# A change to a kernel

A Trainium2 kernel in raw Bass. Each change is traced through the code before it is run; then its result is given, and at the end why.

## The inputs

From the reference program:

~~~python
kernel_name = 'mk_flamingo_gated_d2_seqx_r4_2cfd16'
~~~

The reference program's inputs, by name, type and shape:

~~~text
x: float32 [4, 512, 512]
ctx_1024: float32 [4, 512, 256]
g_xattn: float32 [2]
g_ffn: float32 [2]
L0_xattn_Wq: float32 [128, 256]
L0_xattn_bq: float32 [128]
L0_xattn_Wk: float32 [128, 256]
L0_xattn_bk: float32 [128]
L0_ffn_Wg: float32 [8, 512, 512]
L0_ffn_Wu: float32 [8, 512, 512]
L0_ffn_Wd: float32 [8, 512, 512]
L0_ffn_Ga: float32 [2, 512, 64]
L0_ffn_Gb: float32 [2, 64, 512]
L0_ffn_Ua: float32 [2, 512, 64]
L0_ffn_Ub: float32 [2, 64, 512]
L0_ffn_Da: float32 [2, 512, 64]
L0_ffn_Db: float32 [2, 64, 512]
L0_ffn_Wr: float32 [512, 8]
L0_ffn_temperature: float32 [1]
L1_xattn_Wq: float32 [512, 512]
L1_xattn_bq: float32 [512]
L1_xattn_Wk: float32 [256, 512]
L1_xattn_bk: float32 [512]
L1_xattn_Wv: float32 [256, 512]
L1_xattn_bv: float32 [512]
L1_xattn_Wkv_dca: float32 [256, 1024]
L1_xattn_bkv_dca: float32 [1024]
L1_xattn_qn_w: float32 [32]
L1_xattn_qn_b: float32 [32]
L1_xattn_kn_w: float32 [32]
L1_xattn_kn_b: float32 [32]
L1_xattn_kn_dca_w: float32 [32]
L1_xattn_kn_dca_b: float32 [32]
L1_xattn_Wo: float32 [512, 512]
L1_xattn_bo: float32 [512]
L1_ffn_rms_weight: float32 [512]
L1_ffn_router_w: float32 [512, 8]
L1_ffn_w_gate: float32 [8, 512, 256]
L1_ffn_w_up: float32 [8, 512, 256]
L1_ffn_w_down: float32 [8, 256, 512]
L1_ffn_sw_gate: float32 [512, 256]
L1_ffn_sw_up: float32 [512, 256]
L1_ffn_sw_down: float32 [256, 512]
~~~

## The kernel

This version passes the check below. Parts that the changes do not touch are left out, as marked.

~~~python
import concourse.bass as bass
from concourse import mybir
from contextlib import ExitStack
LOWER = 0.5 - 0.28768207245178085
CENTER = 0.36787944117144233
class Queue:
    def __init__(self, name):
        self.name, self.items, self.count = name, [], 0
    def op(self, fn, *waits, inc=True):
        self.items.append((fn, waits, (self.name, 1) if inc else None))
        self.count += inc
        return (self.name, self.count)
    def replay(self, eng, sems):
        seen = {}
        for fn, waits, inc in self.items:
            for name, value in waits:
                if value > seen.get(name, 0):
                    eng.wait_ge(sems[name], value)
                    seen[name] = value
            ins = fn(eng) if fn else None
            if inc:
                ins.then_inc(sems[inc[0]], inc[1])
class Turns:
    def __init__(self, places):
        self.places, self.at, self.free, self.held = places, 0, [()] * len(places), [False] * len(places)
    def take(self):
        i = next(j % len(self.places) for j in range(self.at, self.at + len(self.places))
                 if not self.held[j % len(self.places)])
        self.at = i + 1
        self.held[i] = True
        return i, self.places[i], self.free[i]
    def release(self, i, *tokens):
        self.free[i], self.held[i] = tokens, False
def flamingo(nc, a, out):
    f32, f32r = mybir.dt.float32, mybir.dt.float32r
    ALU, ACT, X_ = mybir.AluOpType, mybir.ActivationFunctionType, mybir.AxisListType.X
    P = 128
    SCALE = 32.0 ** -0.5
    pe, act, dve, pool, sp = (Queue(n) for n in ("pe", "act", "dve", "pool", "sp"))
    streams = {}
    def dma(dst, src, stream, *waits):
        sp.items.append((lambda e: e.dma_start(dst, src), waits, (stream, 16)))
        streams[stream] = streams.get(stream, 0) + 16
        return (stream, streams[stream])
    keep = ExitStack()
    def tensors(stack):
        return lambda name, shape, dt=f32: stack.enter_context(nc.sbuf_tensor(name, shape, dt))
    sb = tensors(keep)
    PS = keep.enter_context(nc.psum_tensor("PS", [P, 8, 512], f32))
    X = sb("X", [P, 16, 512])
    ident = sb("ident", [P, P])
    TG = sb("TG", [P, 4])
    graw = sb("graw", [P, 4])
    tinv = sb("tinv", [P, 2])
    RANK = sb("RANK", [P, 8])
    mhalf = sb("mhalf", [P, 64])
    WT = sb("WT", [P, 16, 8])
    st = sb("st", [P, 16, 6])
    mv = sb("mv", [P, 16, 2])
    vv = sb("vv", [P, 64])
    yy = sb("yy", [P, 64])
    tt_ = sb("tt_", [P, 64])
    rw, rs = [], []
    def barrier():
        for q in (pe, act, dve, pool, sp):
            q.items.append((None, tuple((o.name, o.count) for o in (pe, act, dve, pool) if o is not q), None))
    dma(graw[:, :], a["g"], "ld_c")
    cl = dma(tinv[:, 0:1], a["temp"], "ld_c")
    t = pool.op(lambda e: e.memset(ident[:, :], 0.0))
    t_id = pool.op(lambda e: e.affine_select(out=ident[:, :], in_=ident[:, :], compare_op=ALU.not_equal, fill=1.0,
                                             base=0, pattern=[[-1, P]], channel_multiplier=1), t)
    t_mh = pool.op(lambda e: e.memset(mhalf[:, :], -0.5))
    for i in range(8):
        t_rank = dve.op(lambda e, i=i: e.memset(RANK[:, i:i + 1], 8.0 - i))
    t_tg = act.op(lambda e: e.activation(TG[:, :], graw[:, :], ACT.Tanh), cl)
    t_ti = dve.op(lambda e: e.reciprocal(tinv[:, 1:2], tinv[:, 0:1]), cl)
    dve.items.append((None, (t_tg,), None))
    factors = Turns(list(range(4)))
    def rsqrt(var, eps, n, *waits, q=pool):
        i, _, free = factors.take()
        v, y, w = (x[:, 16 * i:16 * i + n] for x in (vv, yy, tt_))
        t = q.op(lambda e: e.tensor_scalar(v, var, eps, None, ALU.add), *waits)
        t = q.op(lambda e: e.tensor_tensor(y, v, mhalf[:, 0:n], ALU.pow), t, *free)
        t = q.op(lambda e: e.tensor_tensor(w, y, y, ALU.mult), t)
        t = q.op(lambda e: e.tensor_tensor(w, w, v, ALU.mult), t)
        t = q.op(lambda e: e.tensor_scalar(w, w, -0.5, 1.5, ALU.mult, ALU.add), t)
        return i, y, q.op(lambda e: e.tensor_tensor(y, y, w, ALU.mult), t)
    def rsqrt_of(src, scale, eps, n, q, t):
        i, _, free = factors.take()
        v, y, w = (x[:, 16 * i:16 * i + n] for x in (vv, yy, tt_))
        t = dve.op(lambda e: e.tensor_scalar(v, src, scale, eps, ALU.mult, ALU.add), t, *free)
        t = pool.op(lambda e: e.tensor_tensor(y, v, mhalf[:, 0:n], ALU.pow), t)
        if q is dve:
            for _ in range(2):
                yield
        t = q.op(lambda e: e.tensor_tensor(w, y, y, ALU.mult), t)
        t = q.op(lambda e: e.tensor_tensor(w, w, v, ALU.mult), t)
        t = q.op(lambda e: e.tensor_scalar(w, w, -0.5, 1.5, ALU.mult, ALU.add), t)
        return i, y, q.op(lambda e: e.tensor_tensor(y, y, w, ALU.mult), t)
    def row_stats(ts, *waits):
        for i in ts:
            s = dve.op(lambda e, i=i: e.bn_stats(st[:, i, :], X[:, i, :]), *waits)
        for i in ts:
            s = dve.op(lambda e, i=i: e.bn_aggr(mv[:, i, :], st[:, i, :]), s)
        return s
    def transpose4(src, banks, *waits):
        i, bank, free = banks.take()
        def fn(e):
            for c in range(4):
                last = e.transpose(PS[:, bank, c * P:(c + 1) * P], src(c), ident[:, :])
            return last
        return i, bank, pe.op(fn, *waits, *free)
    def mm3(e, out_, a_, b_, start, stop):
        e.matmul(out_, a_[0], b_[0], start=start, stop=False)
        e.matmul(out_, a_[0], b_[1], start=False, stop=False)
        return e.matmul(out_, a_[1], b_[0], start=False, stop=stop)
    def both(pair, *index):
        return tuple(x[index] for x in pair)
    def pair_of(sb, name, shape):
        return tuple(sb(name + h, shape, f32r) for h in "hl")
    ALL = slice(None)
    def split(dst, src, q, *waits):
        th = act.op(lambda e: e.activation(dst[0], src, ACT.Copy), *waits)
        return th, q.op(lambda e: e.tensor_tensor(dst[1], src, dst[0].bitcast(f32), ALU.subtract), th)
    def row_tools(sb, tag, NW, wide):
        WK_ = [sb(f"wrk{tag}{i}", [P, 512]) for i in range(NW)]
        gsum = [sb(f"gsum{tag}{i}", [P, 4, 16]) for i in range(4)]
        rows, stats = Turns(WK_), Turns(gsum)
        def head_norm(src, t, dst, *free, wide=wide):
            s3 = src[:, :].rearrange("p (h d) -> p h d", d=32)
            gi, gs, gfree = stats.take()
            def b32(v):
                return v.unsqueeze(2).to_broadcast([P, 16, 32])
            t = dve.op(lambda e: e.tensor_reduce(gs[:, 0, :], s3, axis=X_, op=ALU.add), t, *gfree)
            t = dve.op(lambda e: e.tensor_scalar(gs[:, 1, :], gs[:, 0, :], 1.0 / 32, None, ALU.mult), t)
            t = wide.op(lambda e: e.tensor_tensor(s3, s3, b32(gs[:, 1, :]), ALU.subtract), t)
            yield
            if wide is pool:
                yield
            i, sq, fr = rows.take()
# ... lines 141 to 144 left out
            rows.release(i, t)
            iq, y, t = yield from rsqrt_of(gs[:, 2, :], 1.0 / 32, 1e-6, 16, wide, t)
            if wide is pool:
                yield
            t = wide.op(lambda e: e.tensor_tensor(dst.rearrange("p (h d) -> p h d", d=32), s3, b32(y), ALU.mult),
                       t, *free)
            stats.release(gi, t)
            factors.release(iq, t)
            return t
        return rows, head_norm
    def rounds(*gens):
        gens = list(gens)
        while gens:
            gens = [g for g in gens if next(g, "done") != "done"]
    Kd = nc.dram_tensor("Kd", (4, 4, 2, P, 512), f32, kind="Internal").ap()
    Vd = nc.dram_tensor("Vd", (4, 512, 512), f32, kind="Internal").ap()
# ... lines 161 to 163 left out
    sb = tensors(ph)
    wqT, wkT = pair_of(sb, "wqT", [P, 2, P]), pair_of(sb, "wkT", [P, 2, P])
    bqk = sb("bqk", [P, 2])
    CT = [sb("CTa", [P, 2, 512])] * 2
    qT = [pair_of(sb, "qTa", [P, 512])] * 2
    kT = [pair_of(sb, "kTa", [P, 512])] * 2
    CY = [pair_of(sb, f"CY{i}", [P, 2, 768]) for i in range(2)]
    AT = [sb(f"ATa{i}", [P, 4, 512]) for i in range(2)]
    ATT = pair_of(sb, "ATTa", [P, 4, 512])
    XN = [sb(f"XNa{i}", [P, 512]) for i in range(2)]
    XT = pair_of(sb, "XTa", [P, 4, 512])
# ... lines 175 to 179 left out
    def load_ct(b):
        for c in range(2):
            ct_loaded[b] = dma(CT[0][:, c, :], a["ctxT"][b, c * P:(c + 1) * P, :], "ld_ct", *used_ct[0])
    def split_ct(b):
        s_ = b % 2
        for lo, to, n in ((0, 0, 512), (384, 512, 112), (496, 752, 16)):
            th, tl = split(both(CY[s_], ALL, ALL, slice(to, to + n)), CT[0][:, :, lo:lo + n], dve, ct_loaded[b],
                           *cy_used[s_], *cy_free[s_], *t_zero)
        used_ct[0] = (tl,)
        cy_ready[b] = (th, tl)
        if b < 3:
            load_ct(b + 1)
# ... lines 192 to 210 left out
    for c in CY:
        for x in c:
            t_zero.append(pool.op(lambda e, x=x: e.memset(x[:, :, 624:752].bitcast(f32), 0.0)))
    split_ct(0)
    w_free = []
# ... lines 216 to 219 left out
    def stats():
        for g in range(4):
            for i in range(4 * g, 4 * g + 4):
                t = row_stats([i], xl[i | 3])
                if i % 2:
                    yield
            sl = slice(4 * g, 4 * g + 4)
            i, y, r = rsqrt(mv[:, sl, 1], 1e-5, 4, t, t_mh)
            r = pool.op(lambda e, y=y, sl=sl: e.tensor_scalar(rstd0[:, sl], y, 1.0, None, ALU.mult), r)
            factors.release(i, r)
            r = pool.op(lambda e, sl=sl: e.tensor_tensor(nmr[:, sl], mv[:, sl, 0], rstd0[:, sl], ALU.mult), r)
            first[g] = pool.op(lambda e, sl=sl: e.tensor_scalar(nmr[:, sl], nmr[:, sl], -1.0, None, ALU.mult), r)
            yield
    def l0_front(b):
        s_, made = b % 2, []
        for j, (w, dst) in enumerate(((wqT, qT[s_]), (wkT, kT[s_]))):
            i, bank, free = banks.take()
            def fn(e, w=w, bank=bank):
                for c in range(2):
                    last = mm3(e, PS[:, bank, :], both(w, ALL, c), both(CY[s_], ALL, c, slice(0, 512)), c == 0, c == 1)
                return last
            made.append((i, bank, pe.op(fn, *w_split, *cy_ready[b], *free)))
# ... lines 242 to 253 left out
        for m in range(6):
# ... lines 255 to 260 left out
            if 1 <= m < 5:
# ... lines 262 to 264 left out
                t = dve.op(lambda e, k=k, bank=bank: e.tensor_reduce(
                    mx[:, 0, k:k + 1], PS[:, bank, :], axis=X_, op=ALU.max), t)
                t = dve.op(lambda e, k=k: e.tensor_scalar(mx[:, 1, k:k + 1], mx[:, 0, k:k + 1], -1.0, None, ALU.mult), t)
                done[n] = act.op(lambda e, k=k, n=n, bank=bank: e.activation(
                    AT[s_][:, n, :], PS[:, bank, :], ACT.Exp, bias=mx[:, 1, k:k + 1],
                    accum_out=sm[:, 0, k:k + 1]), t, *used_at[s_])
                banks.release(i, done[n])
            if m < 4:
                i, bank, free = banks.take()
                got[m] = i, bank, pe.op(lambda e, n=m, bank=bank: mm3(
                    e, PS[:, bank, :], both(qT[s_], ALL, slice(n * P, (n + 1) * P)), both(kT[s_], ALL), True, True),
                    th, tl, *free)
                used_qk[0] = (got[m][2],)
            yield
        l0_tok[b] = at
    def l0_back(b):
        s_ = b % 2
        tats, txt = [], []
        def normal(n):
            k = b * 4 + n
            return act.op(lambda e, k=k, n=n: e.activation(
                XN[n % 2][:, :], X[:, k, :], ACT.Identity, bias=nmr[:, k:k + 1], scale=rstd0[:, k:k + 1]),
                first[b], *xn_free[n % 2])
        def row(n, xn):
            i, bank, t = transpose4(lambda c: XN[n % 2][:, c * P:(c + 1) * P], banks, xn, t_id)
            xn_free[n % 2] = (t,)
            def drain():
                txt.extend(split(both(XT, ALL, ALL, slice(n * P, (n + 1) * P)),
                                 PS[:, bank, :].rearrange("p (c t) -> p c t", c=4), dve, t, *att_free[0]))
                banks.release(i, *txt[-2:])
            return drain
        def weights(c):
            i, bank, t = transpose4(lambda n: AT[s_][:, n, c * P:(c + 1) * P], banks, l0_tok[b])
            used_at[s_] = (t,)
            def drain():
                tats.extend(split(both(ATT, ALL, c), PS[:, bank, :], dve, t, *att_free[0]))
                banks.release(i, *tats[-2:])
            return drain
# ... lines 303 to 311 left out
            drain()
        while b not in l0_tok:
            yield
        for c in range(4):
            drain = weights(c)
            yield
            drain()
        yield
        for n in range(4):
            k = b * 4 + n
            i, bank, free = banks.take()
            for h in range(2):
                def fn(e, h=h, n=n, bank=bank):
                    for c in (2 * h, 2 * h + 1):
                        last = mm3(e, PS[:, bank, :], both(XT, ALL, c, slice(n * P, (n + 1) * P)),
                                   both(ATT, ALL, c), c == 0, c == 3)
                    return last
                t = pe.op(fn, *txt, *tats, *free)
                if n == 3 and h:
                    att_free[0] = (t,)
                yield
            x_ = dve.op(lambda e, k=k, bank=bank: e.scalar_tensor_tensor(
                X[:, k, :], PS[:, bank, :], TG[:, 0:1], X[:, k, :], ALU.mult, ALU.add), t, t_tg)
            banks.release(i, x_)
    KN = [sb("KN", [P, 4, 512])] * 2
    VO = [sb(f"VO{i}", [P, 512]) for i in range(2)]
    KH = [sb(f"KH{i}", [P, 512], f32r) for i in range(2)]
    KL = [sb(f"KL{i}", [P, 512], f32r) for i in range(2)]
    rows, head_norm = row_tools(sb, "a", 7, dve)
    Kb = Turns([6, 7])
    kn_free, vo_free, kh_free = [()], [(), ()], [(), ()]
    def keys_values(b):
        s_ = b % 2
        def key_tile(n):
            i, bank, free = Kb.take()
            t = project_tile(n, WK, WKd, bank, free)
            wi, wk, fr = rows.take()
            bias = bk3 if n == 3 else bk
            yield
            t = dve.op(lambda e: e.tensor_tensor(wk[:, :], PS[:, bank, :], bias[:, :], ALU.add), t, wl1, *fr)
            Kb.release(i, t)
            kn_t[n] = yield from head_norm(wk, t, KN[s_][:, n, :], *kn_free[0])
            rows.release(wi, kn_t[n])
        def value_tile(n):
            i, bank, free = Kb.take()
            t = project_tile(n, WV, WVd, bank, free)
            vo, bias = VO[n % 2], bv3 if n == 3 else bv
            yield
            t = dve.op(lambda e: e.tensor_tensor(vo[:, :], PS[:, bank, :], bias[:, :], ALU.add), t, wl1, *vo_free[n % 2])
            Kb.release(i, t)
            vo_free[n % 2] = (dma(Vd[b, n * P:(n + 1) * P, :], vo[:, :], f"st_v{n % 2}", t),)
            yield
        def project_tile(n, w, wd, bank, free):
            prods = [(w, n * P if n < 3 else 512, c) for c in range(2)]
            if n == 3:
                prods += [(wd, 640, c) for c in range(2)]
            def fn(e):
                for j, (w_, o, c) in enumerate(prods):
                    last = mm3(e, PS[:, bank, :], both(CY[s_], ALL, c, slice(o, o + P)), both(w_, ALL, c),
                               j == 0, j == len(prods) - 1)
                return last
            t = pe.op(fn, *w_free, *cy_ready[b], *free)
            cy_free[s_] = (t,)
            return t
        def key_group(g):
# ... lines 377 to 387 left out
            yield
            tl = pool.op(lambda e: e.tensor_tensor(
                kl[:, :], wk[:, :], kh[:, :].bitcast(f32), ALU.subtract), th, *kh_free[g % 2])
            rows.release(wi, tl)
            dma(Kd[b, g, 0], kh[:, :].bitcast(f32), f"st_k{g % 2}", th)
            kh_free[g % 2] = (dma(Kd[b, g, 1], kl[:, :].bitcast(f32), f"st_k{g % 2}", tl),)
            yield
        kn_t = [None] * 4
        for tile in (key_tile, value_tile):
            for n in range(4):
                active.append(tile(n))
                yield
        kv_done.append(b)
        while None in kn_t:
            yield
        for g in range(4):
# ... lines 404 to 406 left out
    def l0_all():
        for b in range(4):
            gens = [l0_back(b)] + ([l0_front(0)] if b == 0 else [])
            if b < 3:
                while b - 1 not in kv_done and b >= 1:
                    gens[:] = [g for g in gens if next(g, "done") != "done"]
                    yield
# ... lines 414 to 421 left out
    def kv_all():
        for b in range(4):
            while b not in cy_ready:
                yield
            for _ in keys_values(b):
                active[:] = [x for x in active if next(x, "done") != "done"]
                yield
        while active:
            active[:] = [x for x in active if next(x, "done") != "done"]
            yield
# ... lines 432 to 435 left out
    def router_top2(sc, mask, k, m_, *waits):
        sh = [P, 16, 8]
        def bc(v):
            return v[:, :].unsqueeze(2).to_broadcast(sh)
        rk = RANK[:, :].unsqueeze(1).to_broadcast(sh)
        t = waits
        for r in range(2):
            t = dve.op(lambda e: e.tensor_reduce(m_[:, :], sc[:, :, :], axis=X_, op=ALU.max), *t)
            t = dve.op(lambda e: e.tensor_tensor(k[:, :, :], sc[:, :, :], bc(m_), ALU.is_equal), t)
            t = dve.op(lambda e: e.tensor_tensor(k[:, :, :], k[:, :, :], rk, ALU.mult), t, t_rank)
            t = dve.op(lambda e: e.tensor_reduce(m_[:, :], k[:, :, :], axis=X_, op=ALU.max), t)
            t = dve.op(lambda e: e.tensor_tensor(k[:, :, :], k[:, :, :], bc(m_), ALU.is_equal), t)
            if r == 0:
                t = dve.op(lambda e: e.tensor_copy(mask[:, :, :], k[:, :, :]), t)
                t = (dve.op(lambda e: e.scalar_tensor_tensor(
                    sc[:, :, :], k[:, :, :], -10.0, sc[:, :, :], ALU.mult, ALU.add), t),)
            else:
                t = dve.op(lambda e: e.tensor_tensor(mask[:, :, :], mask[:, :, :], k[:, :, :], ALU.add), t)
        return t
    def moe(L, F, experts, n_router, weigh, scaled, lora):
        ph = ExitStack()
        sb = tensors(ph)
        NF = F // P
        rw[:] = [sb(f"rw{L}{i}", [P, 16, 8]) for i in range(6)]
        rs[:] = [sb(f"rs{L}{i}", [P, 16]) for i in range(4)]
        SCL, OFF = (sb(f"{n}{L}", [P, 16]) for n in ("SCL", "OFF"))
        HH = sb(f"HH{L}", [P, 4, 2048], f32r)
        HL = sb(f"HL{L}", [P, 4, 2048], f32r)
        W = {"g": [sb(f"Wg{L}{h}", [P, 4, F], f32r) for h in "hl"],
             "u": [sb(f"Wu{L}{h}", [P, 4, F], f32r) for h in "hl"],
             "d": [sb(f"Wd{L}{h}", [P, NF, 512], f32r) for h in "hl"]}
        STG = [sb(f"STG{L}{i}", [P, 4 * F]) for i in range(2)]
        SG = sb(f"SG{L}", [P, NF, 512])
        MT = [sb(f"MT{L}{i}", [P, 512]) for i in range(2)]
        MH = sb(f"MH{L}", [P, NF, 512], f32r)
        ML = sb(f"ML{L}", [P, NF, 512], f32r)
        RB = sb(f"RB{L}", [P, 4, 16], f32r)
        LG = sb(f"LG{L}", [P, 16, 8])
        RR = sb(f"RR{L}", [P, 4, 8])
        if scaled:
            rmsw = sb(f"rmsw{L}", [P, 4])
            rl = dma(rmsw[:, :], a["rmsw"], f"ld_r{L}")
        if lora:
            LA = sb(f"LA{L}", [64, 512])
            LB = sb(f"LB{L}", [64, 512])
        banks = Turns(list(range(8)))
        rl = dma(RR[:, :, :], a[f"router{L}"].rearrange("(c p) e -> p c e", p=P), f"ld_r{L}")
        slot_free = {"g": (), "u": (), "d": ()}
        ready = {}
        stage_free = [(), ()]
        lora_free = [()]
        nst = [0]
        def prep(e_, which):
            if e_ >= len(experts):
                return
            s_ = nst[0] % 2
            nst[0] += 1
            stg = STG[s_]
            src = experts[e_][which]
            cols = F if which in "gu" else 512
            t = dma(stg[:, :].rearrange("p (c f) -> p c f", f=cols), src.rearrange("(c p) f -> p c f", p=P),
                    f"ld_s{L}{s_}", *stage_free[s_])
            if lora and e_ < 2:
                dma(LA[:, :], a[f"lora_{which}a"][e_], f"ld_l{L}", *lora_free[0])
                tl = dma(LB[:, :], a[f"lora_{which}b"][e_], f"ld_l{L}", *lora_free[0])
                for c in range(4):
                    i, bank, free = banks.take()
                    tm = pe.op(lambda e, c=c, bank=bank: e.matmul(
                        PS[:, bank, :], LA[:, c * P:(c + 1) * P], LB[:, :], start=True, stop=True), tl, *free)
                    td = dve.op(lambda e, c=c, bank=bank, stg=stg: e.tensor_tensor(
                        stg[:, c * 512:(c + 1) * 512], PS[:, bank, :], stg[:, c * 512:(c + 1) * 512], ALU.add), tm, t)
                    banks.release(i, td)
                lora_free[0] = (tm,)
                t = td
            wh, wl_ = (w[:, :, :].rearrange("p c f -> p (c f)") for w in W[which])
            th = act.op(lambda e: e.activation(wh, stg[:, :], ACT.Copy), t, *slot_free[which])
            tl = dve.op(lambda e: e.tensor_tensor(wl_, stg[:, :], wh.bitcast(f32), ALU.subtract), th, *slot_free[which])
            stage_free[s_] = (tl,)
            ready[e_, which] = (th, tl)
        factor_ready = {}
        def factor_group(g):
            sl = slice(4 * g, 4 * g + 4)
            s = row_stats(range(4 * g, 4 * g + 4))
            iq, y, r = rsqrt(mv[:, sl, 1], 1e-5, 4, s)
            if scaled:
                r = pool.op(lambda e: e.tensor_tensor(OFF[:, sl], y, y, ALU.mult), r)
                r = pool.op(lambda e: e.tensor_tensor(OFF[:, sl], OFF[:, sl], mv[:, sl, 1], ALU.mult), r)
                iq2, y2, r = rsqrt(OFF[:, sl], 1e-6, 4, r)
                r = pool.op(lambda e: e.tensor_tensor(SCL[:, sl], y, y2, ALU.mult), r)
                factors.release(iq2, r)
            else:
                r = pool.op(lambda e: e.tensor_scalar(SCL[:, sl], y, 1.0, None, ALU.mult), r)
            factors.release(iq, r)
            r = pool.op(lambda e: e.tensor_tensor(OFF[:, sl], mv[:, sl, 0], SCL[:, sl], ALU.mult), r)
            factor_ready[g] = pool.op(lambda e: e.tensor_scalar(OFF[:, sl], OFF[:, sl], -1.0, None, ALU.mult), r)
        def to_parts(k, i, bank, t):
            if scaled:
                for c in range(4):
                    th = act.op(lambda e, c=c: e.activation(
                        HH[:, c, k * P:(k + 1) * P], PS[:, bank, c * P:(c + 1) * P], ACT.Copy,
                        scale=rmsw[:, c:c + 1]), t, rl)
                for c in range(4):
                    tl = dve.op(lambda e, c=c: e.scalar_tensor_tensor(
                        HL[:, c, k * P:(k + 1) * P], PS[:, bank, c * P:(c + 1) * P], rmsw[:, c:c + 1],
                        HH[:, c, k * P:(k + 1) * P].bitcast(f32), ALU.mult, ALU.subtract), th)
            else:
                th, tl = split(both((HH, HL), ALL, ALL, slice(k * P, (k + 1) * P)),
                               PS[:, bank, :].rearrange("p (c t) -> p c t", c=4), dve, t)
            banks.release(i, th, tl)
            hr[k // 4] = (th, tl)
        sg_free, mt_free = [()] * NF, [(), ()]
        m_free = [()] * NF
        nmt = [0]
        sg_t, m_t = {}, {}
        def gate(e_, j):
            wh, wl_ = W["g"]
            for f in range(NF):
                i, bank, free = banks.take()
                def fn(e, f=f, bank=bank):
                    for c in range(4):
                        rh_, rl_ = (h[:, c, j * 512:(j + 1) * 512] for h in (HH, HL))
                        fs = slice(f * P, (f + 1) * P)
                        e.matmul(PS[:, bank, :], wh[:, c, fs], rh_, start=c == 0, stop=False)
                        e.matmul(PS[:, bank, :], wh[:, c, fs], rl_, start=False, stop=False)
                        last = e.matmul(PS[:, bank, :], wl_[:, c, fs], rh_, start=False, stop=c == 3)
                    return last
                t = t_pe = pe.op(fn, *ready[e_, "g"], *hr[j], *free)
                yield
                t = act.op(lambda e, f=f, bank=bank: e.activation(SG[:, f, :], PS[:, bank, :], ACT.Silu),
                           t, *sg_free[f])
                sg_t[f] = t
                banks.release(i, t)
                if f == NF - 1:
                    slot_free["g"] = (t_pe,)
        def up(e_, j):
            wh, wl_ = W["u"]
            for f in range(NF):
                i, bank, free = banks.take()
                def fn(e, f=f, bank=bank):
                    for c in range(4):
                        rh_, rl_ = (h[:, c, j * 512:(j + 1) * 512] for h in (HH, HL))
                        fs = slice(f * P, (f + 1) * P)
                        e.matmul(PS[:, bank, :], wh[:, c, fs], rh_, start=c == 0, stop=False)
                        e.matmul(PS[:, bank, :], wh[:, c, fs], rl_, start=False, stop=False)
                        last = e.matmul(PS[:, bank, :], wl_[:, c, fs], rh_, start=False, stop=c == 3)
                    return last
                t = t_pe = pe.op(fn, *ready[e_, "u"], *free)
                yield
                n = nmt[0] % 2
                nmt[0] += 1
                tm = dve.op(lambda e, f=f, n=n, bank=bank: e.tensor_tensor(
                    MT[n][:, :], PS[:, bank, :], SG[:, f, :], ALU.mult), t, sg_t[f], *mt_free[n])
                banks.release(i, tm)
                sg_free[f] = (tm,)
                th = act.op(lambda e, f=f, n=n: e.activation(MH[:, f, :], MT[n][:, :], ACT.Copy), tm, *m_free[f])
                tl = pool.op(lambda e, f=f, n=n: e.tensor_tensor(
                    ML[:, f, :], MT[n][:, :], MH[:, f, :].bitcast(f32), ALU.subtract), th, *m_free[f])
                mt_free[n] = (tl,)
                m_t[f] = (th, tl)
                if f == NF - 1:
                    slot_free["u"] = (t_pe,)
        def down(e_, j, final):
            wh, wl_ = W["d"]
            for q in range(4):
                i, bank, free = banks.take()
                def fn(e, q=q, bank=bank):
                    for f in range(NF):
                        mh, ml = (m[:, f, q * P:(q + 1) * P] for m in (MH, ML))
                        e.matmul(PS[:, bank, :], mh, wh[:, f, :], start=f == 0, stop=False)
                        e.matmul(PS[:, bank, :], mh, wl_[:, f, :], start=False, stop=False)
                        last = e.matmul(PS[:, bank, :], ml, wh[:, f, :], start=False, stop=f == NF - 1)
                    return last
                waits = [w for f in range(NF) for w in m_t[f]]
                t = pe.op(fn, *ready[e_, "d"], *waits, *free)
                k = 4 * j + q
                w = WT[:, k, e_:e_ + 1] if e_ < n_router else TG[:, 3:4]
                tx = dve.op(lambda e, k=k, w=w, bank=bank: e.scalar_tensor_tensor(
                    X[:, k, :], PS[:, bank, :], w, X[:, k, :], ALU.mult, ALU.add), t, twt)
                banks.release(i, tx)
                if final:
                    dma(out[k * P:(k + 1) * P, :], X[:, k, :], "st_out", tx)
            for f in range(NF):
                m_free[f] = (t,)
            slot_free["d"] = (t,)
        hr = {}
        turned = None
        gens = [gate(0, 0), up(0, 0)]
        factor_group(0)
        for k in range(17):
            if k in (2, 6, 10):
                factor_group((k + 2) // 4)
            last = turned
            if k < 16:
                n = nmt[0] % 2
                nmt[0] += 1
                xn = act.op(lambda e, k=k, n=n: e.activation(
                    MT[n][:, :], X[:, k, :], ACT.Identity, bias=OFF[:, k:k + 1], scale=SCL[:, k:k + 1]),
                    factor_ready[k // 4], *mt_free[n])
                i, bank, t = transpose4(lambda c, n=n: MT[n][:, c * P:(c + 1) * P], banks, xn)
                mt_free[n] = (t,)
                turned = k, i, bank, t
            if last:
                to_parts(*last)
            if k == 1:
                rh = act.op(lambda e: e.activation(RB[:, :, 0:8], RR[:, :, :], ACT.Copy), rl)
                rlo = dve.op(lambda e: e.tensor_tensor(
                    RB[:, :, 8:16], RR[:, :, :], RB[:, :, 0:8].bitcast(f32), ALU.subtract), rh)
            if k in (1, 3):
                prep(0, "gu"[k // 2])
            if k > 4:
                while gens and next(gens[0], "done") == "done":
                    gens.pop(0)
        while gens:
            if next(gens[0], "done") == "done":
                gens.pop(0)
        prep(0, "d")
        i, rbank, rfree = banks.take()
        for j in range(4):
            i2, bank, free = banks.take()
            js = slice(j * 512, (j + 1) * 512)
            def fn(e, bank=bank, js=js):
                for c in range(4):
                    e.matmul(PS[0:16, bank, :], RB[:, c, :], HH[:, c, js], start=c == 0, stop=False)
                    last = e.matmul(PS[0:8, bank, :], RB[:, c, 0:8], HL[:, c, js], start=False, stop=c == 3)
                return last
            t = pe.op(fn, *hr[j], rh, rlo, *free)
            n = nmt[0] % 2
            nmt[0] += 1
            t = act.op(lambda e, n=n, bank=bank: e.activation(MT[n][0:16, :], PS[0:16, bank, :], ACT.Copy),
                       t, *mt_free[n])
            banks.release(i2, t)
            def fn(e, j=j, n=n):
                for c in range(4):
                    o = (4 * j + c) * 16
                    last = e.transpose(PS[:, rbank, o:o + 16], MT[n][0:16, c * P:(c + 1) * P], ident[0:16, 0:16])
                return last
            t = pe.op(fn, t, *rfree)
            mt_free[n] = (t,)
        lg = PS[:, rbank, 0:256].rearrange("p (k e) -> p k e", e=16)
        t2 = dve.op(lambda e: e.tensor_copy(LG[:, :, :], lg[:, :, 8:16]), t)
        t2 = dve.op(lambda e: e.tensor_tensor(LG[:, :, :], lg[:, :, 0:8], LG[:, :, :], ALU.add), t2)
        banks.release(i, t2)
        twt, _ = weigh(LG[:, :, :], t2)
        def all_of(gen):
            for _ in gen:
                pass
        steps = [(e_, j) for e_ in range(len(experts)) for j in range(4)]
        for n, (e_, j) in enumerate(steps):
            nxt = steps[n + 1] if n + 1 < len(steps) else None
            if nxt:
                all_of(gate(*nxt))
                if nxt[1] == 3:
                    prep(nxt[0] + 1, "g")
            down(e_, j, L == 1 and e_ == len(experts) - 1)
            if j == 3:
                prep(e_ + 1, "d")
            if nxt:
                all_of(up(*nxt))
                if nxt[1] == 3:
                    prep(nxt[0] + 1, "u")
        barrier()
        ph.close()
    def bc8(v):
        return v[:, :].unsqueeze(2).to_broadcast([P, 16, 8])
    def weigh0(lg, t):
        z, s_, w, fb, k, mask = rw
        a_, b_, c_, d_ = rs
        t = tf = dve.op(lambda e: e.tensor_scalar(z[:, :, :], lg, tinv[:, 1:2], None, ALU.mult), t, t_ti)
        t = act.op(lambda e: e.activation(s_[:, :, :], z[:, :, :], ACT.Tanh, scale=0.5), t)
        t = dve.op(lambda e: e.tensor_scalar(s_[:, :, :], s_[:, :, :], 1.0, 0.5, ALU.add, ALU.mult), t)
        t1 = dve.op(lambda e: e.tensor_scalar(z[:, :, :], s_[:, :, :], LOWER, None, ALU.is_ge), t)
        t2 = dve.op(lambda e: e.tensor_scalar(mask[:, :, :], s_[:, :, :], 0.5, None, ALU.is_le), t)
        t3 = dve.op(lambda e: e.tensor_scalar(k[:, :, :], s_[:, :, :], CENTER, None, ALU.subtract), t)
        t3 = dve.op(lambda e: e.scalar_tensor_tensor(
            k[:, :, :], k[:, :, :], -1.0, k[:, :, :], ALU.mult, ALU.max), t3)
# ... lines 711 to 714 left out
        t = dve.op(lambda e: e.tensor_reduce(a_[:, :], w[:, :, :], axis=X_, op=ALU.add), t)
        tn = dve.op(lambda e: e.tensor_scalar(b_[:, :], a_[:, :], 1e-8, None, ALU.is_lt), t)
        t = dve.op(lambda e: e.tensor_copy(s_[:, :, :], fb[:, :, :]), tb)
        t = router_top2(fb, mask, k, c_, t)
        t = dve.op(lambda e: e.tensor_tensor(s_[:, :, :], s_[:, :, :], mask[:, :, :], ALU.mult), t)
        t = dve.op(lambda e: e.tensor_reduce(c_[:, :], s_[:, :, :], axis=X_, op=ALU.add), t)
        t = dve.op(lambda e: e.tensor_scalar(c_[:, :], c_[:, :], 1e-8, None, ALU.max), t)
        t = dve.op(lambda e: e.reciprocal(c_[:, :], c_[:, :]), t)
        t = dve.op(lambda e: e.tensor_tensor(c_[:, :], c_[:, :], b_[:, :], ALU.mult), t, tn)
# ... lines 724 to 727 left out
        t = dve.op(lambda e: e.tensor_reduce(c_[:, :], w[:, :, :], axis=X_, op=ALU.add), t)
        t = dve.op(lambda e: e.tensor_scalar(c_[:, :], c_[:, :], 1e-8, None, ALU.max), t)
        t = dve.op(lambda e: e.reciprocal(c_[:, :], c_[:, :]), t)
        t = dve.op(lambda e: e.tensor_scalar(c_[:, :], c_[:, :], TG[:, 2:3], None, ALU.mult), t)
        return dve.op(lambda e: e.tensor_tensor(WT[:, :, :], w[:, :, :], bc8(c_), ALU.mult), t), tf
    def weigh1(lg, t):
# ... lines 734 to 746 left out
        t = dve.op(lambda e: e.reciprocal(c_[:, :], c_[:, :]), t)
        t = dve.op(lambda e: e.tensor_scalar(c_[:, :], c_[:, :], TG[:, 3:4], None, ALU.mult), t)
        return dve.op(lambda e: e.tensor_tensor(WT[:, :, :], w[:, :, :], bc8(c_), ALU.mult), t), tf
    moe(0, 512, [{"g": a["Wg0"][e_], "u": a["Wu0"][e_], "d": a["Wd0"][e_]} for e_ in range(8)],
        8, weigh0, False, True)
    ph = ExitStack()
    sb = tensors(ph)
    NPB = 3
    Wq, Wo = pair_of(sb, "Wq1", [P, 4, 512]), pair_of(sb, "Wo1", [P, 4, 512])
    bq, bt = (sb(f"{n}1", [P, 512]) for n in ("bq", "bt"))
    XS = pair_of(sb, "XS1", [P, 4, 512])
    QN = [sb(f"QN1{i}", [P, 4, 512]) for i in range(2)]
    V = [sb(f"V1{i}", [P, 4, 512]) for i in range(2)]
    TH = [sb("TH", [P, 512], f32r)]
    TL = [sb("TL", [P, 512], f32r)]
    QS = [sb(f"QS{i}", [96, 4, 512], f32r) for i in range(2)]
    KS = [sb(f"KS{i}", [96, 4, 512], f32r) for i in range(2)]
    Pt = [sb(f"Pt{i}", [P, 2, 512]) for i in range(NPB)]
    PT = [sb(f"PT{i}", [P, 2, 512]) for i in range(2)]
    CX = pair_of(sb, "CX1", [P, 4, 512])
    mxs = sb("mxs", [P, 4, 2, 4])
    ssum = sb("ssum", [P, 4, 6])
    RS = [sb(f"RS1{i}", [P, 4, 2, 4]) for i in range(2)]
    rows, head_norm = row_tools(sb, "b", 7, pool)
    w2_raw = ((V[1], Wq, "Wq1"), (QN[1], Wo, "Wo1"))
    w2_loaded = [dma(raw[:, :, :], a[name].rearrange("(c p) f -> p c f", p=P), "ld_w2" + name)
# ... lines 773 to 775 left out
    def split_w2(j):
        w2[j] = split(both(w2_raw[j][1], ALL, ALL, ALL), w2_raw[j][0][:, :, :], dve, w2_loaded[j])
# ... lines 778 to 787 left out
    def xrows(b):
        for k in range(4 * b, 4 * b + 4):
            s = row_stats([k])
            yield
        iq, y, r = rsqrt(mv[:, 4 * b:4 * b + 4, 1], 1e-5, 4, s)
        yield
        yield
# ... lines 795 to 797 left out
        for n in range(5):
            if n < 4:
                if n:
                    wi, wk, fr = rows.take()
                xn = dve.op(lambda e, n=n, wk=wk: e.tensor_scalar(
                    wk[:, :], X[:, 4 * b + n, :], mv[:, 4 * b + n, 0:1], y[:, n:n + 1], ALU.subtract, ALU.mult), r, *fr)
                now = wi, wk, xn
            if n:
                i, bank, t = transpose4(lambda c, wk=last[1]: wk[:, c * P:(c + 1) * P], Mb, last[2])
                rows.release(last[0], t)
                def drain(n=n - 1, i=i, bank=bank, t=t):
                    ts = split(both(XS, ALL, ALL, slice(n * P, (n + 1) * P)),
                               PS[:, bank, :].rearrange("p (c t) -> p c t", c=4), dve, t, *free_of["xt"])
                    xs_t.extend(ts)
                    Mb.release(i, *ts)
                drains.append(drain)
            last = now
            yield "stop"
        factors.release(iq, xn)
        tok["xs", b], tok["read", b] = xs_t, xn
    def queries(b):
        tok["v", b] = dma(V[b % 2][:, :, :], Vd[b].rearrange("(n p) f -> p n f", p=P), f"ld_v{b % 2}",
                          *kv_stored, *v_free[b % 2])
        for n in range(4):
            i, bank, free = Mb.take()
            for c in range(4):
                t = pe.op(lambda e, n=n, c=c, bank=bank: mm3(
                    e, PS[:, bank, :], both(XS, ALL, c, slice(n * P, (n + 1) * P)), both(Wq, ALL, c), c == 0, c == 3),
                    *tok["xs", b], *w2[0], *free)
                if c < 3:
                    yield
            free_of["xt"] = (t,)
            def drain(n=n, i=i, bank=bank, t=t):
                wi, wk, fr = rows.take()
                td = dve.op(lambda e: e.tensor_tensor(wk[:, :], PS[:, bank, :], bq[:, :], ALU.add), t, wl2, *fr)
                Mb.release(i, td)
                norms.append(norm_tile(b, n, wi, wk, td))
            drains.append(drain)
            yield "stop"
    def norm_tile(b, n, wi, wk, td):
        td = yield from head_norm(wk, td, QN[b % 2][:, n, :], *free_of[f"qn{b % 2}"],
                                  wide=pool if b else dve)
        rows.release(wi, td)
        tok["qn", b] = td
        if n == 3:
            tok["full", b] = True
    def stacks(b, g):
        s_ = g % 2
        for p, part in enumerate((0, 0, 1)):
            tk = dma(KS[s_][32 * p:32 * p + 32, :, :].bitcast(f32),
                     Kd[b, g, part].rearrange("(h r) t -> r h t", r=32), f"ks{s_}", *kv_stored, *stack_free[s_])
        i, bank, t = transpose4(lambda n: QN[b % 2][:, n, g * P:(g + 1) * P], Tb, tok["qn", b])
        if g == 3:
            free_of[f"qn{b % 2}"] = (t,)
        wi, wk, fr = rows.take()
        ty = act.op(lambda e: e.activation(
            wk[:, :], PS[:, bank, :], ACT.Identity, bias=lnp[:, 1:2], scale=lnp[:, 0:1]), t, t_lnp, *fr)
        Tb.release(i, ty)
        TH_, TL_ = TH[0], TL[0]
        yield
        th = act.op(lambda e: e.activation(TH_[:, :], wk[:, :], ACT.Copy), ty, *free_of["th"])
        yield
        tl = pool.op(lambda e: e.tensor_tensor(
            TL_[:, :], wk[:, :], TH_[:, :].bitcast(f32), ALU.subtract), th, *free_of["th"])
        rows.release(wi, tl)
        for p, part, t in ((0, TH_, th), (2, TH_, th), (1, TL_, tl)):
            for hl in range(4):
                td = dma(QS[s_][32 * p:32 * p + 32, hl, :].bitcast(f32), part[32 * hl:32 * hl + 32, :].bitcast(f32),
                         f"qs{s_}", t, *stack_free[s_])
        free_of["th"] = (td,)
        tok["stack", b, g] = (tk, td)
        yield
    fast, slow, tails, factor_rows = [], [], [], []
    units = [(b, g, q, pr) for b in range(4) for g in range(4) for q in range(4) for pr in range(2)]
    def scores(n):
# ... lines 873 to 875 left out
        def fn(e):
            for j in range(2):
                last = e.matmul(PS[:, bk_[j], :], QS[s_][:, 2 * pr + j, q * P:(q + 1) * P],
                                KS[s_][:, 2 * pr + j, :], start=True, stop=True)
            return last
# ... lines 881 to 886 left out
        t1 = dve.op(lambda e: e.tensor_reduce(mxs[:, m, 0, 2:4], PS[:, b0:b0 + 2, 496:512], axis=X_, op=ALU.max), t)
        t1 = dve.op(lambda e: e.tensor_scalar(mxs[:, m, 1, :], mxs[:, m, 0, :], -SCALE, None, ALU.mult), t1)
        tok["max", n] = (t1, i, b0, old)
    def exponentials(n):
        m, pb = n % 4, Pt[n % NPB]
        t1, i, b0, old = tok["max", n]
        for j in range(2):
            act.op(lambda e, j=j: e.activation(
                pb[:, j, 0:496], PS[:, b0 + j, 0:496], ACT.Exp, bias=mxs[:, m, 1, j:j + 1], scale=SCALE,
                accum_out=ssum[:, m, j:j + 1]), t1, *p_free[n % NPB], *old)
            te = act.op(lambda e, j=j: e.activation(
                pb[:, j, 496:512], PS[:, b0 + j, 496:512], ACT.Exp, bias=mxs[:, m, 1, 2 + j:3 + j], scale=SCALE,
                accum_out=ssum[:, m, 2 + j:3 + j]), t1)
        Sb.release(i, te)
        tok["exp", n] = te
# ... lines 902 to 928 left out
    def turn(n):
        pb, pt = Pt[n % NPB], PT[n % 2]
        for j in range(2):
            i, bank, t = transpose4(lambda c, j=j: pb[:, j, c * P:(c + 1) * P], Tb, *tok["p", n])
            if j == 0:
                t_ = act.op(lambda e, j=j, bank=bank: e.activation(pt[:, j, :], PS[:, bank, :], ACT.Copy),
                            t, *pt_free[n % 2])
            else:
                t_ = dve.op(lambda e, j=j, bank=bank: e.tensor_copy(pt[:, j, :], PS[:, bank, :]),
                            t, *pt_free[n % 2])
# ... lines 939 to 947 left out
        def fn(e):
            for c in range(4):
                for j in range(2):
                    h = 2 * pr + j
                    last = e.matmul(PS[32 * h:32 * h + 32, bank, q * P:(q + 1) * P],
                                    V[b % 2][:, c, (4 * g + h) * 32:(4 * g + h) * 32 + 32],
                                    pt[:, j, c * P:(c + 1) * P], start=c == 0, stop=c == 3,
                                    tile_position=(0, 32 * h))
            return last
# ... lines 957 to 965 left out
    def mixed(b, g, wi, wk, t):
        while b and ("projected", b - 1) not in tok:
            yield
        ts = split(both(CX, ALL, g), wk[:, :], pool, t, *free_of["cx"])
        rows.release(wi, *ts)
        tok["cxt", b] = ts
    def project(b, ring=Mb):
        for n in range(4):
            tb = pool.op(lambda e, k=4 * b + n: e.tensor_tensor(X[:, k, :], X[:, k, :], bt[:, :], ALU.add),
                         tok["read", b], t_bt)
            i, bank, free = ring.take()
            for c in range(4):
                t = pe.op(lambda e, n=n, c=c, bank=bank: mm3(
                    e, PS[:, bank, :], both(CX, ALL, c, slice(n * P, (n + 1) * P)), both(Wo, ALL, c), c == 0, c == 3),
                    *tok["cxt", b], *w2[1], *free)
                if c < 3:
                    yield
            if n == 3:
                free_of["cx"] = (t,)
            def drain(n=n, k=4 * b + n, i=i, bank=bank, t=t, tb=tb):
                if n == 3:
                    tok["projected", b] = True
                t_ = dve.op(lambda e: e.scalar_tensor_tensor(
                    X[:, k, :], PS[:, bank, :], TG[:, 1:2], X[:, k, :], ALU.mult, ALU.add), t, tb)
                ring.release(i, t_)
            drains.append(drain)
            yield "stop"
    def drain_all():
        while drains:
            drains.pop(0)()
    def run(gen):
        for y in gen:
            drain_all()
            if y == "stop":
                norms[:] = [x for x in norms if next(x, "done") != "done"]
# ... lines 1001 to 1008 left out
    free_of["qn1"] = w2[1]
    t_bt = dve.op(lambda e: e.tensor_scalar(bt[:, :], bt[:, :], TG[:, 1:2], None, ALU.mult), wl2)
    rounds(stacks(0, 0))
    slow.append(xrows(1))
    def advance(gens, times=1):
        for _ in range(times):
            while gens:
                y = next(gens[0], "done")
                if y == "stop":
                    return
                if y != "done":
                    break
                gens.pop(0)
    def finish(gens):
        while gens:
            drain_all()
            advance(gens)
        drain_all()
    scores(0)
    for n in range(len(units) + 3):
        m = n % 32
        if n < len(units):
            b, g, q, pr = units[n]
            exponentials(n)
        if 1 <= n <= len(units):
            small(n - 1)
        if n + 1 < len(units):
            scores(n + 1)
        drain_all()
        if 2 <= n <= len(units) + 1:
            turn(n - 2)
        if n >= 3:
            mix(n - 3)
        if n < len(units):
            if m % 8 == 0 and g < 3:
                fast.append(stacks(b, g + 1))
            if m == 4 and b:
                slow.append(project(b - 1))
            if m == (4 if b else 0) and b < 3:
                slow.append(queries(b + 1))
                if b < 2:
                    slow.append(xrows(b + 2))
            if m == 25 and b < 3:
                while ("full", b + 1) not in tok:
                    drain_all()
                    advance(slow)
                    norms[:] = [x for x in norms if next(x, "done") != "done"]
                fast.append(stacks(b + 1, 0))
            advance(factor_rows)
            norms[:] = [x for x in norms if next(x, "done") != "done"]
            advance(fast)
            advance(slow, 2 if m >= 4 or not b else 1)
            advance(tails)
        else:
            advance(factor_rows)
    slow.append(project(3, Tb))
    finish(fast)
    finish(tails)
    finish(slow)
    barrier()
    ph.close()
    experts = [{"g": a["Wg1"][e_], "u": a["Wu1"][e_], "d": a["Wd1"][e_]} for e_ in range(8)]
    experts.append({"g": a["sg"], "u": a["su"], "d": a["sd"]})
    moe(1, 256, experts, 8, weigh1, True, False)
    sems = {n: keep.enter_context(nc.semaphore("s_" + n)) for n in ("pe", "act", "dve", "pool", *streams)}
    with keep:
        block = keep.enter_context(nc.Block())
        @block.sync
        def _(eng):
            sp.replay(eng, sems)
            eng.wait_ge(sems["st_out"], streams["st_out"])
        @block.tensor
        def _(eng):
            pe.replay(eng, sems)
        @block.scalar
        def _(eng):
            act.replay(eng, sems)
        @block.vector
        def _(eng):
            dve.replay(eng, sems)
        @block.gpsimd
        def _(eng):
            pool.replay(eng, sems)
def kernel(**inputs):
    import numpy as np
# ... lines 1094 to 1096 left out
    def rows(x, n=128):
        return np.broadcast_to(x.reshape(1, -1), (n, x.size))
    def per_head(x):
        return np.stack([x[..., 0:32], x[..., 32:64]])
# ... lines 1101 to 1130 left out
    arrays = {"in_" + n: np.ascontiguousarray(x) for n, x in arrays.items()}
    nc = bacc.Bacc("TRN2", target_bir_lowering=False, num_devices=1)
    aps = {n[3:]: nc.dram_tensor(n, x.shape, mybir.dt.from_np(x.dtype), kind="ExternalInput").ap()
           for n, x in arrays.items()}
    out = nc.dram_tensor("out_0", (2048, 512), mybir.dt.float32, kind="ExternalOutput").ap()
# ... lines 1136 to 1139 left out
~~~

## The check

Each version is built for the chip and then run in the instruction-level simulator with its race detector on. The run must end, and the outputs must be finite and agree with the reference within bounds. A version can fail by a data race, a semaphore race, a deadlock, NaN or inf, wrong values, a read of memory that it has not written, or a refusal by the build. The simulator fills memory that was never written with NaN and refuses most reads of bytes that still belong to an earlier tile. The race detector takes semaphore waits and drains, with what follows from them, as order. Queue order serves between TensorE's matmuls and transposes, except in the row-tile case below; on another engine it does not order a compute instruction's write after an earlier compute instruction's read, whatever the distance. It also counts as data races, when nothing orders them, two engines on one PSUM bank and 32-partition quadrant, reads included; two matmuls from different row tiles of one tiling mode into one bank and quadrant; and two Pool instructions in which different Q7 cores both read or both write the same 16 partitions, the cores being counted from each operand's start partition. A wait on an engine's compute instruction covers its earlier compute instructions. Most reads of SBUF or PSUM bytes last written under another tensor's name are refused, padding included.

## Change 1, to the kernel above

~~~diff
--- before.py
+++ after.py
@@ -103,6 +103,25 @@
         for i in ts:
             s = dve.op(lambda e, i=i: e.bn_aggr(mv[:, i, :], st[:, i, :]), s)
         return s
+    SCL, OFF = (sb(n, [P, 16]) for n in ("SCL", "OFF"))
+    factor_ready = {}
+    def factor_group(g, scaled):
+        sl = slice(4 * g, 4 * g + 4)
+        if g in factor_ready:
+            return
+        s = row_stats(range(4 * g, 4 * g + 4))
+        iq, y, r = rsqrt(mv[:, sl, 1], 1e-5, 4, s)
+        if scaled:
+            r = pool.op(lambda e: e.tensor_tensor(OFF[:, sl], y, y, ALU.mult), r)
+            r = pool.op(lambda e: e.tensor_tensor(OFF[:, sl], OFF[:, sl], mv[:, sl, 1], ALU.mult), r)
+            iq2, y2, r = rsqrt(OFF[:, sl], 1e-6, 4, r)
+            r = pool.op(lambda e: e.tensor_tensor(SCL[:, sl], y, y2, ALU.mult), r)
+            factors.release(iq2, r)
+        else:
+            r = pool.op(lambda e: e.tensor_scalar(SCL[:, sl], y, 1.0, None, ALU.mult), r)
+        factors.release(iq, r)
+        r = pool.op(lambda e: e.tensor_tensor(OFF[:, sl], mv[:, sl, 0], SCL[:, sl], ALU.mult), r)
+        factor_ready[g] = pool.op(lambda e: e.tensor_scalar(OFF[:, sl], OFF[:, sl], -1.0, None, ALU.mult), r)
     def transpose4(src, banks, *waits):
         i, bank, free = banks.take()
         def fn(e):
@@ -333,6 +352,9 @@
             x_ = dve.op(lambda e, k=k, bank=bank: e.scalar_tensor_tensor(
                 X[:, k, :], PS[:, bank, :], TG[:, 0:1], X[:, k, :], ALU.mult, ALU.add), t, t_tg)
             banks.release(i, x_)
+        yield
+        if b < 3:
+            factor_group(b, False)
     KN = [sb("KN", [P, 4, 512])] * 2
     VO = [sb(f"VO{i}", [P, 512]) for i in range(2)]
     KH = [sb(f"KH{i}", [P, 512], f32r) for i in range(2)]
@@ -458,7 +480,6 @@
         NF = F // P
         rw[:] = [sb(f"rw{L}{i}", [P, 16, 8]) for i in range(6)]
         rs[:] = [sb(f"rs{L}{i}", [P, 16]) for i in range(4)]
-        SCL, OFF = (sb(f"{n}{L}", [P, 16]) for n in ("SCL", "OFF"))
         HH = sb(f"HH{L}", [P, 4, 2048], f32r)
         HL = sb(f"HL{L}", [P, 4, 2048], f32r)
         W = {"g": [sb(f"Wg{L}{h}", [P, 4, F], f32r) for h in "hl"],
@@ -512,22 +533,6 @@
             tl = dve.op(lambda e: e.tensor_tensor(wl_, stg[:, :], wh.bitcast(f32), ALU.subtract), th, *slot_free[which])
             stage_free[s_] = (tl,)
             ready[e_, which] = (th, tl)
-        factor_ready = {}
-        def factor_group(g):
-            sl = slice(4 * g, 4 * g + 4)
-            s = row_stats(range(4 * g, 4 * g + 4))
-            iq, y, r = rsqrt(mv[:, sl, 1], 1e-5, 4, s)
-            if scaled:
-                r = pool.op(lambda e: e.tensor_tensor(OFF[:, sl], y, y, ALU.mult), r)
-                r = pool.op(lambda e: e.tensor_tensor(OFF[:, sl], OFF[:, sl], mv[:, sl, 1], ALU.mult), r)
-                iq2, y2, r = rsqrt(OFF[:, sl], 1e-6, 4, r)
-                r = pool.op(lambda e: e.tensor_tensor(SCL[:, sl], y, y2, ALU.mult), r)
-                factors.release(iq2, r)
-            else:
-                r = pool.op(lambda e: e.tensor_scalar(SCL[:, sl], y, 1.0, None, ALU.mult), r)
-            factors.release(iq, r)
-            r = pool.op(lambda e: e.tensor_tensor(OFF[:, sl], mv[:, sl, 0], SCL[:, sl], ALU.mult), r)
-            factor_ready[g] = pool.op(lambda e: e.tensor_scalar(OFF[:, sl], OFF[:, sl], -1.0, None, ALU.mult), r)
         def to_parts(k, i, bank, t):
             if scaled:
                 for c in range(4):
@@ -620,10 +625,10 @@
         hr = {}
         turned = None
         gens = [gate(0, 0), up(0, 0)]
-        factor_group(0)
+        factor_group(0, scaled)
         for k in range(17):
             if k in (2, 6, 10):
-                factor_group((k + 2) // 4)
+                factor_group((k + 2) // 4, scaled)
             last = turned
             if k < 16:
                 n = nmt[0] % 2
@@ -679,6 +684,7 @@
         def all_of(gen):
             for _ in gen:
                 pass
+        factor_ready.clear()
         steps = [(e_, j) for e_ in range(len(experts)) for j in range(4)]
         for n, (e_, j) in enumerate(steps):
             nxt = steps[n + 1] if n + 1 < len(steps) else None
@@ -1044,6 +1050,8 @@
                 fast.append(stacks(b, g + 1))
             if m == 4 and b:
                 slow.append(project(b - 1))
+            if b == 3 and m in (20, 24, 28):
+                factor_group(m // 4 - 5, True)
             if m == (4 if b else 0) and b < 3:
                 slow.append(queries(b + 1))
                 if b < 2:
~~~

### Trace

1. The hunks in order.
   - New at function level: `SCL, OFF` [P,16], dict `factor_ready`, and `factor_group(g, scaled)` with an early return. It writes `st`, `mv`, `vv/yy/tt_`, `SCL` and `OFF`.
   - `l0_back` gains a `yield` and `factor_group(b, False)` for b < 3.
   - `moe` loses its own `SCL/OFF`, `factor_ready` and `factor_group`, and its calls now pass `scaled`.
   - `factor_ready.clear()` runs before `steps`.
   - The unit loop calls `factor_group(m // 4 - 5, True)` at b = 3, m = 20, 24, 28, so g = 0, 1, 2.
   - No PSUM bank and no new semaphore is touched.

2. Do the groups carry the right flags and survive to their reader? Phase 0 fills keys 0, 1, 2 with `scaled` False, and `moe(0, ..., False, True)` is unscaled. In that moe, `factor_group(0)`, then k = 2 (g = 1) and k = 6 (g = 2), return early. At k = 10, g = 3 is computed. The last use of `factor_ready[k // 4]` is k = 15, before the clear. In layer 1, keys 0 to 2 are rebuilt with True. `moe(1, ..., True, False)` reuses them and adds g = 3. Without the clear, layer 1 would keep stale factors; the clear closes that.

3. Is X final when the early statistics are taken?
   - In phase 0, `l0_back(b)` writes rows 4b to 4b+3 through `x_`, and its call comes after all four.
   - In layer 1, row k gets `X + bt` on Pool and then the `TG[:, 1:2]` add in `project`'s drain. `project(2)` is queued at b = 3, m = 4. Each tile has three plain yields and one "stop", and `advance(slow, 2)` takes two per unit, so a tile costs two units. If the queue is clear, all four tiles are issued near m = 11 and drained by m = 12 or 13.
   - Group 2 is taken at m = 28. Groups 0 and 1 come from `project(0)` and `project(1)`, queued two and one blocks earlier. `slow` is in order, and the m == 25 loop of block 2 forces `queries(3)` through, which stands behind `project(1)`.
   - `project(3, Tb)` touches group 3 only, which moe 1 computes after the barrier.

4. `row_stats` gets no waits. Does the read of X see `x_`'s write on the same engine? Row 4b+3 is the closest case. After `x_` comes the added `yield`, which lets the other generators issue work. Then `bn_stats` of rows 4b, 4b+1 and 4b+2 come before the read of 4b+3. The Trainium skill's VectorE page says a same-engine read after write is unsafe back to back, and that one intervening DVE op or a semaphore removes the stale read. At least three 512-element instructions intervene. Row 4b+2 has two of them, plus the DVE work of the yields between tiles. Parts of `l0_all` that set the interleaving are left out, so a semaphore wait in between cannot be shown; the distance can. Some risk stays here.

5. In layer 1 the write of row 11 is separated from its read by about fifteen units. Each has `mxs` reduces followed by `tensor_scalar(..., t1)`, a DVE wait on a DVE token. That covers the earlier write. The preceding Pool write of X is covered too, because the drain waits `tb`.

6. Does rewriting `st` and `mv` in phase 0 overtake earlier readers? `stats()` had Pool read `mv[:, sl, 0:2]`, ending in `first[g]`. `normal` waits `first[b]`; its XN goes through the PE transpose, the split into `XT`, the matmul and `x_`, which waits for it. DVE has therefore passed the Pool reads and the old `bn_aggr` read of `st` before the new `bn_stats`. That chain closes both write-after-read cases. Inside the call, `bn_aggr` waits `s`, the last `bn_stats`.

7. `mv` and `st` in layer 1: `xrows(0..2)` read them on DVE and Pool in earlier blocks. `xn` on DVE feeds the PE transposes, then `XS`, `queries` and `head_norm`, on which the scores of blocks 0 to 2 rest. DVE's waits for those scores cover the reads long before m = 20.

8. `rsqrt` writes `v` waiting only on its argument, not on `free`. Can it overwrite a slot still being read?
   - Earlier DVE readers of `v` (`rsqrt_of` with q = dve): the argument is `s`, a new DVE token, which covers all earlier DVE instructions.
   - Earlier Pool readers: with q = dve, DVE waits the `pow`'s token before `s`; with q = pool, both reads of `v` (the `pow` and `w * v`) are followed by a Pool op that waits their token, so every later Pool instruction stands behind that wait.
   - This matters for g = 2 at m = 28, which may reuse the two slots of g = 0, since each scaled call takes two of four.
   - The second `rsqrt` waits Pool token `r`; the last DVE reads of `v`, block 0's norms, are far behind and were waited for.
   - `y` is written only with `*free`, and `w` follows it through `t`.

9. Can `factors.take()` run out of slots? In phase 0, a key tile holds one across two yields, and tiles start one per step, so at most two are held at once; the unscaled call needs one and releases it before returning. At b = 3 the norms of `queries(3)` are done ("full", 3), as is `xrows(3)`, so two slots are free for a scaled call. The body of `factor_rows`' generators is left out; nothing printed shows a slot held there.

10. `SCL` and `OFF` themselves. Moe 0's ACT reads of them are followed by that moe's closing `barrier()`, so the layer 1 Pool writes are ordered after them. In moe 1, ACT reads columns 0 to 11 waiting `factor_ready[0..2]`, which are still valid Pool tokens. `OFF` is written by Pool before each read of a column, under the same persistent name. The Pool ops are SBUF-only on 128 partitions, each waiting for the previous, so Q7 cores do not overlap. `mhalf` is ready, because `stats()` waited `t_mh` on Pool before any of these calls.

11. Space. The two tensors add 128 bytes to the attention phases, nothing to the moe phases. Layer 1, per partition:
    - Persistent: 32768 + 512 + 16 + 16 + 8 + 32 + 256 + 512 + 384 + 128 + 768 = 35400.
    - Phase: 32768 + 4096 + 16384·3 + 4096 + 32768 + 12288 + 8192 + 16384 + 128 + 96 + 256 + 14336 + 1024 = 175584.
    - The sum is 210984, and with 128 it is 211112, against about 212,800 usable. That leaves about 1,700 bytes for the unseen small tensors such as `lnp`. Phase 0's total cannot be formed from the printed lines.

12. Is there a cycle? The added DVE instructions wait only on earlier DVE tokens, and the Pool ones on DVE, Pool and released slot tokens already issued. Every wait points backward in emission order, so none arises.

13. Weighing: no printed line gives a failure. The riskiest new access is `bn_stats` of X row 4b+3 after `x_` on the same queue. It is closed by the three `bn_stats` placed before it and by whatever the new `yield` lets in. Smaller doubts are the unseen small allocations and slot holders. The arithmetic is unchanged, so values should agree. The forecast is a pass.

Verdict before the run: it passes the check (chance of passing: 84 in 100).

### Result

The version failed with a data race.

~~~text
RaceCondition: Single-core race (core 0)
READ(X) without proper synchronization with prior op WRITE(X) which is DVE instruction #189, but this READ is only synchronized with DVE instructions through #186.
Prior Instruction I-16675 : DVE TensorScalarPtr wait:S[s_pe]>=48 out=[dt.float32@X_set+1536:[[8192, 128], [1, 512]]] in=[dt.float32@PS_set+2560:[[4096, 128], [1, 512]], dt.float32@TG_set:[[4, 128], [1, 1]], dt.float32@X_set+1536:[[8192, 128], [1, 512]]] op0=AluOpType.mult reverse0=False op1=AluOpType.add reverse1=False apply_transpose=False is_tensor_scalar_addr=False is_scalar_tensor_tensor=True is_tensor_tensor_scan=False negate_second_output=False  update:S[s_dve]++1
Current Instruction I-16679 : DVE BNStats out=[dt.float32@st_set+18:[[96, 128], [1, 6]]] in=[dt.float32@X_set+1536:[[8192, 128], [1, 512]]]  update:S[s_dve]++1
~~~

## Trying a fix

The write is `x_`, DVE #189: offset 1536 is 3 × 512, so it adds to X row 3 at b = 0. The read, I-16679, is the `bn_stats` of that row: its output offset, 18, is 3 × 6 in `st`. DVE is ordered only through #186. The added `factor_group(b, False)` calls `row_stats` with no waits. Step 4 named the pair but let three earlier `bn_stats` stand for order; ids I-16675 and I-16679 leave room for just those, and queue distance is no wait. The repair gives the first read a wait on the last `x_`. A wait on that count covers rows 0 to 2 too, so one token passed through `factor_group` serves. The layer 1 calls have later DVE waits, such as `t1` in `scores`; the moe calls follow cross-engine waits.

~~~diff
--- before.py
+++ after.py
@@ -106,9 +106,9 @@
     SCL, OFF = (sb(n, [P, 16]) for n in ("SCL", "OFF"))
     factor_ready = {}
-    def factor_group(g, scaled):
+    def factor_group(g, scaled, *waits):
         sl = slice(4 * g, 4 * g + 4)
         if g in factor_ready:
             return
-        s = row_stats(range(4 * g, 4 * g + 4))
+        s = row_stats(range(4 * g, 4 * g + 4), *waits)
         iq, y, r = rsqrt(mv[:, sl, 1], 1e-5, 4, s)
         if scaled:
@@ -355,5 +355,5 @@
         yield
         if b < 3:
-            factor_group(b, False)
+            factor_group(b, False, x_)
     KN = [sb("KN", [P, 4, 512])] * 2
     VO = [sb(f"VO{i}", [P, 512]) for i in range(2)]
~~~

Each early group in phase 0 now waits for the DVE count of row 4b+3, which covers all four rows. The token is already issued on the same queue, so no cycle can form. No tensor, slot or semaphore is added, and the first run reached the simulator, so space and slot turns held at build. What remains is a later hazard hidden by this stop, mainly the layer 1 groups at m = 20, 24 and 28; their chains look closed. Chance of passing: 88 in 100.

The patched version passed the check.

The pass confirms that the missing order was the only fault that the check saw; the patched version was not run on a chip. The token cures it and keeps the whole change. The read of row 4b now waits for the write of row 4b+3 as well, which follows on from using one token for the whole group. The calls without a token, in layer 1 and in `moe`, drew no report and need no mending by this run.

## Why change 1 failed

For the check, a VectorE read after a VectorE write of the same bytes needs a semaphore wait or a drain that covers the write; between compute instructions it gives queue order only to TensorE's matmuls and transposes, except in the row-tile case. Before the change these rows were read in `moe`, after the phase change. The VectorE page of the Trainium skill reports that one intervening DVE op removed the stale read, so whether a chip would read stale data at this distance is unclear.

The trace in hindsight. Step 4 took a measured remedy of the VectorE page as order: "At least three 512-element instructions intervene." The check's own text counts "semaphore waits and drains, with what follows from them", so distance on DVE counts for nothing. `op` adds only the waits it is given, and the printed call gave `row_stats` none.

The question to ask was which wait had stood between write and read before the move. The printed `barrier()` gives DVE no wait on its own count, but in the passing kernel the `bn_aggr` waits on `s` in group 0 cover the earlier writes of X before groups 1 to 3 are read. In the patched version group 0 returns early in the first `moe`; there the printed chain of `prep`, from the DVE add `td` through the ACT copy `th` back to DVE, covers them before group 3 is read at k = 10.

Step 13 repeats the closure and adds "whatever the new `yield` lets in", which no printed line shows to be order. Step 5 rested on a real wait, `t1`, and the pass of the patched version agrees with it.

To carry over. When a VectorE read is moved up behind a VectorE write of the same bytes, look for a semaphore wait or a drain between them that covers the write, directly or through other engines; intervening instructions on that queue are not order for this race detector.
